# Deformable convolution block followed by a gated mixture-of-experts convolution

A Trainium2 kernel in Tile, and a series of changes to it. Each change is traced through the code, then its result is given.

The `dense` path walks bands of eight output rows: for each image it builds interpolation tables in DRAM (`x_table`, `y_table`), loads them back into `x_wts` and `y_wts`, forms weights, samples with matmuls into PSUM and convolves the samples. Python generators such as `tables`, `pixels` and `conv` interleave the work of several bands and images, and `manual_schedule` keeps the code order on each engine. The `general` path gathers pixels by indirect DMA instead, and `reach` counts the entries of `most` below `REACH` so that a path can be chosen. `layer1` then applies batch norm, Relu and the residual in `prepare`, mixes the expert weights by the gate, and runs the second convolution with `product` and `collect`. Data dependencies on tiles and the release of slots are turned into semaphore waits by the framework.

## The inputs

The reference program's inputs, by name, type and shape:

~~~text
x: float32 [8, 128, 64, 64]
L0_conv_off_w: float32 [27, 128, 3, 3]
L0_conv_off_b: float32 [27]
L0_conv_w: float32 [128, 128, 3, 3]
L0_conv_b: float32 [128]
L0_conv_gamma: float32 [128]
L0_conv_beta: float32 [128]
L1_conv_gate_w: float32 [4, 128]
L1_conv_gate_b: float32 [4]
L1_conv_gate_bias: float32 [4]
L1_conv_expert_w: float32 [4, 128, 128, 3, 3]
L1_conv_expert_b: float32 [4, 128]
L1_conv_shared_w: float32 [128, 128, 3, 3]
L1_conv_shared_b: float32 [128]
~~~

## The kernel

This version passes the check below. Parts that the changes do not touch are left out, as marked.

~~~python
from contextlib import ExitStack
import concourse.bass as bass
import concourse.tile as tile
from concourse import mybir
from concourse._compat import with_exitstack
from concourse.masks import make_identity
F32 = mybir.dt.float32
I32 = mybir.dt.int32
AF = mybir.ActivationFunctionType
ALU = mybir.AluOpType
AX = mybir.AxisListType
PSUM = bass.MemoryType.PSUM
DRAM = bass.MemoryType.DRAM
P = 128
H = W = 64
HW = H * W
HP = WP = H + 2
TAPS = 9
NT = HW // P
CH = 512
NCH = HW // CH
TPC = CH // P
TH = NT // 2
NQ = HP * WP // P
TQ = 4
MARGIN = WP + 1
NE = 4
TOPK = 2
GN_EPS = 1e-5
BN_EPS = 1e-5
REACH = 2
NR = 2 * REACH + 1
T = 4
Q = T + 2 * REACH
HALF = Q * Q
NCOL = 15
NROW = H // T
NB = NROW // 2
GT = 3
NGR = NCOL // GT
M = 3 * T
WB = W + 2
ROWPAD = REACH
NQI = H + 2 * ROWPAD
XSTEP = TAPS * T
YSTEP = TAPS * W
GROW = NR * YSTEP
BLOCK = "block"
OFF_AT = 16
XROW = (NCOL + 1) * T * XSTEP
PLANE = 3 * WB
ROW = 3 * PLANE
# ... lines 53 to 71 left out
):
    nc = tc.nc
    B = x.shape[0]
    const = ctx.enter_context(tc.tile_pool(name="const", bufs=1))
    small = ctx.enter_context(tc.tile_pool(name="small", bufs=2))
    dram = ctx.enter_context(tc.tile_pool(name="dram", bufs=1, space=DRAM))
    gsel = const.tile([P, 32, 4], F32, name="gsel")
# ... lines 79 to 88 left out
    nhalf = const.tile([P, 1], F32, name="nhalf")
    nc.gpsimd.memset(nhalf, -0.5)
    db_sb = const.tile([P, 1], F32, name="db_sb")
    gamma_sb = const.tile([P, 1], F32, name="gamma_sb")
    beta_sb = const.tile([P, 1], F32, name="beta_sb")
    ydram = [dram.tile([P, HW], F32, name=f"yd{b}") for b in range(B)]
    ymv = const.tile([P, 2], F32, name="ymv")
    def rsqrt(dst, var, eps):
        ve = small.tile([P, 1], F32, name="ve")
        nc.vector.tensor_scalar(ve, var, eps, None, ALU.add)
        nc.gpsimd.tensor_tensor(dst, ve, nhalf, ALU.pow)
    def group_affine(ps_s, stats, scale=None, shift=None):
        mv = small.tile([P, 2], F32, name="mv")
        nc.vector.bn_aggr(mv, stats)
        pm = ps_s.tile([P, 4], F32, name="pm", tag="pss")
        nc.tensor.matmul(pm[:, 0:1], lhsT=gsel, rhs=mv[:, 0:1], start=True, stop=True)
        d = small.tile([P, 1], F32, name="d")
        nc.vector.tensor_tensor(d, mv[:, 0:1], pm[:, 0:1], ALU.subtract)
        e = small.tile([P, 1], F32, name="e")
        nc.vector.scalar_tensor_tensor(e, d, d, mv[:, 1:2], ALU.mult, ALU.add)
        pv = ps_s.tile([P, 4], F32, name="pv", tag="pss")
        nc.tensor.matmul(pv[:, 0:1], lhsT=gsel, rhs=e, start=True, stop=True)
        gm = small.tile([P, 1], F32, name="gm")
        nc.vector.tensor_tensor(gm, mv[:, 0:1], d, ALU.subtract)
        if scale is None:
            scale = small.tile([P, 1], F32, name="scale")
            shift = small.tile([P, 1], F32, name="shift")
        rsqrt(scale, pv[:, 0:1], GN_EPS)
        nc.vector.scalar_tensor_tensor(shift, gm, -1.0, scale, ALU.mult, ALU.mult)
        pooled = small.tile([P, 1], F32, name="pooled")
        nc.vector.tensor_tensor(pooled, d, scale, ALU.mult)
        return scale, shift, pooled
    def clear_border(t):
        nc.gpsimd.memset(t[:, 0, :], 0.0)
        nc.gpsimd.memset(t[:, HP - 1, :], 0.0)
        nc.gpsimd.memset(t[:, 1 : HP - 1, 0:1], 0.0)
        nc.gpsimd.memset(t[:, 1 : HP - 1, WP - 1 : WP], 0.0)
    def padded(pool, name):
        t = pool.tile([P, HP, WP], F32, name=name)
        clear_border(t)
        return t
    rowwise = [dram.tile([H, 27, W], F32, name=f"rowwise{b}") for b in range(B)]
    colwise = [dram.tile([TAPS, W, H], F32, name=f"colwise{b}") for b in range(B)]
    tables_y, tables_x = (
        [dram.tile([n], F32, name=f"tab{a}{i}") for i in range(2)]
# ... lines 134 to 136 left out
    steps = const.tile([P, NR], F32, name="steps")
    for r in range(NR):
        nc.gpsimd.memset(steps[:, r : r + 1], float(REACH - r))
    ones_r = const.tile([P, 1], F32, name="ones_r")
# ... lines 141 to 143 left out
    most = const.tile([P, B], F32, name="most")
    pads = [const.tile([P, NQI, W], F32, name=f"pad{i}") for i in range(2)]
    count_i = const.tile([1, 1], I32, name="count_i")
    def dense():
        with ExitStack() as st:
            st.enter_context(tc.manual_schedule())
            a1 = st.enter_context(tc.tile_pool(name="d1", bufs=1))
            a2 = st.enter_context(tc.tile_pool(name="d2", bufs=2))
            a3 = st.enter_context(tc.tile_pool(name="d3", bufs=2))
            a6 = st.enter_context(tc.tile_pool(name="d6", bufs=4))
            ps_c = st.enter_context(tc.tile_pool(name="ps_c", bufs=1, space=PSUM))
            ps_q = st.enter_context(tc.tile_pool(name="ps_q", bufs=3, space=PSUM))
            ps_y = st.enter_context(tc.tile_pool(name="ps_y", bufs=1, space=PSUM))
            picked = [a1.tile([P, NCOL, 2, Q, Q], F32, name=f"picked{i}") for i in range(2)]
# ... lines 158 to 160 left out
            offw_sb = a1.tile([P, TAPS, 32], F32, name="offw_sb")
            nc.gpsimd.memset(offw_sb[:, :, 27:32], 0.0)
            offu_sb = [a1.tile([P, 3, 32], F32, name=f"offu_sb{i}") for i in range(2)]
            offb_sb = a1.tile([P, 1], F32, name="offb_sb")
            nc.gpsimd.memset(offb_sb, 0.0)
            ident = a1.tile([P, P], F32, name="ident")
# ... lines 167 to 171 left out
            nudge = a1.tile([P, 2], F32, name="nudge")
            nc.gpsimd.memset(nudge[:, 0:1], -1.0)
            nc.gpsimd.memset(nudge[:, 1:2], 1.0)
            for i, at in ((0, 0), (1, H - 1)):
                for half in (slice(0, W), slice(W, P)):
                    nc.gpsimd.affine_select(
                        out=nudge[half, i : i + 1], in_=nudge[half, i : i + 1],
# ... lines 179 to 181 left out
            place_i = a1.tile([P, 2], I32, name="place_i")
            place = a1.tile([P, 2], F32, name="place")
            beside = a1.tile([P, 1], F32, name="beside")
# ... lines 185 to 199 left out
            combos = [a1.tile([P, H // 2, W], F32, name=f"combo{i}") for i in range(2)]
# ... lines 201 to 206 left out
            x_wts = [a1.tile([P, XROW], F32, name=f"xwts{i}") for i in range(3)]
            y_wts = [a1.tile([P, T, 3, W, 3], F32, name=f"ywts{i}") for i in range(2)]
            for t in y_wts:
                nc.gpsimd.memset(t, 0.0)
            samples = [a1.tile([P, 31, 3, WB], F32, name=f"samples{i}") for i in range(2)]
            dw_sb = a1.tile([P, TAPS, P], F32, name="dw_sb")
            ystats = a1.tile([P, B, NB + 1, 6], F32, name="ystats")
            ymvs = a1.tile([P, B, 2], F32, name="ymvs")
            count_f = a1.tile([1, 1], F32, name="count_f")
            nc.scalar.activation(count_f, nhalf[0:1], AF.Sigmoid)
            xts, ss, late = {}, {}, []
            bands = [(b, j) for b in range(B) for j in range(NB)]
            def pause(n):
                for _ in range(n):
                    yield
            def load_quarter(b, q):
                if b >= B:
                    return
                rows = slice(16 * q, 16 * q + 16)
                nc.sync.dma_start(
                    out=pads[b % 2][:, ROWPAD + 16 * q : ROWPAD + 16 * q + 16],
                    in_=x[b].rearrange("c (h w) -> c h w", w=W)[:, rows],
                )
            def chunks(b):
                return [
                    pads[b % 2][:, ROWPAD + 8 * c : ROWPAD + 8 * c + 8].rearrange(
                        "p h w -> p (h w)"
                    )
                    for c in range(NCH)
                ]
            means = {}
            def statistics(b):
                if b >= B:
                    return
                stats = small.tile([P, NCH, 6], F32, name="stats")
                for c, part in enumerate(chunks(b)):
                    nc.vector.bn_stats(stats[:, c, :], part)
                    if c == NCH - 1:
                        means[b] = small.tile([P, 2], F32, name="mv")
                        nc.vector.bn_aggr(means[b], stats)
                    yield
            def tables(b):
# ... lines 249 to 254 left out
                pm = ps_c.tile([P, CH], F32, name="pm", tag="pc")
                nc.tensor.matmul(pm[:, 0:1], lhsT=gsel, rhs=mv[:, 0:1], start=True, stop=True)
                yield from pause(2)
                d = small.tile([P, 1], F32, name="d")
                nc.vector.tensor_tensor(d, mv[:, 0:1], pm[:, 0:1], ALU.subtract)
                ev = small.tile([P, 1], F32, name="e")
                nc.vector.scalar_tensor_tensor(ev, d, d, mv[:, 1:2], ALU.mult, ALU.add)
                gm = small.tile([P, 1], F32, name="gm")
                nc.vector.tensor_tensor(gm, mv[:, 0:1], d, ALU.subtract)
                yield BLOCK
                pv = ps_c.tile([P, CH], F32, name="pv", tag="pc")
                nc.tensor.matmul(pv[:, 0:1], lhsT=gsel, rhs=ev, start=True, stop=True)
                yield from pause(2)
                ve = small.tile([P, 1], F32, name="ve")
                nc.vector.tensor_scalar(ve, pv[:, 0:1], GN_EPS, None, ALU.add)
                yield from pause(3)
                scale = small.tile([P, 1], F32, name="scale")
                nc.gpsimd.tensor_tensor(scale, ve, nhalf, ALU.pow)
                yield from pause(8)
                shift = small.tile([P, 1], F32, name="shift")
# ... lines 275 to 285 left out
                om = a1.tile([P, 2, HW // 4], F32, name="om", tag="om")
# ... lines 287 to 310 left out
                def tap(j, kx):
                    if kx == 1 and b:
                        pcs[j] = ps_c.tile([P, CH], F32, name="pc", tag="pc")
                    elif kx == 1:
                        pcs[j] = ps_q.tile([P, 2, CH], F32, name="pq")[:, 0]
# ... lines 316 to 326 left out
                def taken(j):
                    return pcs.pop(j).rearrange("p (t w) -> p t w", w=W)
                def block(j):
                    yield BLOCK
                    for kx in (1, 0, 2):
                        tap(j, kx)
                    yield from pause(2)
# ... lines 334 to 379 left out
                def turned_in(engine, k, outs, parts, v):
                    parts = slice(W + parts.start, W + parts.stop)
                    engine.dma_start(
                        out=raw_off[parts, v, 0].rearrange("p (u h) -> p u h", u=3),
                        in_=colwise[b][k::3].rearrange("s w h -> w s h")[outs],
                    )
                for k in range(3):
                    lo, hi = max(0, k - 1), min(H, H + k - 1)
                    places = [(slice(lo, hi), slice(lo + 1 - k, hi + 1 - k), k)]
                    if k == 2:
                        places.append((slice(0, 1), slice(0, 1), 0))
                    if k == 0:
                        places.append((slice(H - 1, H), slice(H - 1, H), 2))
                    for outs, parts, v in places:
                        nc.sync.dma_start(out=raw_off[parts, v], in_=by_row[outs, 0::2, k])
                        by_column.append((k, outs, parts, v))
                for k, *where in by_column:
                    turned_in(nc.sync if b or k == 0 else nc.gpsimd, k, *where)
                yield from pause(50)
                def moved(side, t, *dims):
                    one = raw_off[sides[side], 0, t, 0:1]
                    step = {"v": [6 * W, 3], "j": [1, W], "u": [W + 1, 3]}
                    return bass.AP(
                        tensor=one.tensor, offset=one.offset - 1,
                        ap=[list(one.ap[0])] + [step[d] for d in dims],
                    )
                def store_x(j0, j1, engine):
                    for w, n, slot in ((0, 2, NCOL * T), (W - 2, 2, NCOL * T + 2), (2, NCOL * T, 0)):
                        engine.dma_start(
                            out=bass.AP(
                                tensor=x_table[b].tensor,
                                offset=x_table[b].offset + j0 * XROW + slot * XSTEP,
                                ap=[[XSTEP, n], [XROW, j1 - j0], [1, XSTEP]],
                            ),
                            in_=dist[W + w : W + w + n, j0 * XSTEP : j1 * XSTEP].rearrange(
                                "p (j k) -> p j k", k=XSTEP
                            ),
                        )
# ... lines 418 to 420 left out
                by_x = dist[sides[1]].rearrange("p (j u v) -> p j u v", v=3, u=3)
                def nudged(parts):
                    for i in range(2):
                        one = raw_off[parts, 2 * i, 0]
                        nc.vector.tensor_scalar(one, one, nudge[parts, i : i + 1], None, ALU.add)
                def distances_y():
                    nc.vector.tensor_copy(by_y, moved(0, 0, "v", "j", "u"))
                    nc.vector.tensor_copy(by_y[:, :, 0, 0], raw_off[sides[0], :, 0, 2 * W])
                    nc.vector.tensor_copy(by_y[:, :, W - 1, 2], raw_off[sides[0], :, 0, W - 1])
                def distances_x():
                    for out_, in_ in (
                        (by_x, moved(1, 0, "j", "u", "v")),
                        (by_x[:, 0, 0], raw_off[sides[1], :, 0, 2 * W]),
                        (by_x[:, W - 1, 2], raw_off[sides[1], :, 0, W - 1]),
                    ):
                        nc.vector.tensor_scalar(out_, in_, in_tile, None, ALU.add)
                if b:
                    nudged(slice(0, P))
                    distances_y()
                    yield from pause(2)
                    distances_x()
                    store_x(0, NROW // 2, nc.sync)
                    store_x(NROW // 2, NROW, nc.sync)
                    yield from pause(2)
                else:
                    nudged(sides[0])
                    distances_y()
                work = a1.tile([P, NR, YSTEP], F32, name="work", tag="om")
                one_of = lambda i: work[0:W, i]
                def tent(i):
                    nc.scalar.activation(
                        one_of(i), dist[0:W], AF.Abs, bias=steps[0:W, i : i + 1]
                    )
                    yield
                    nc.scalar.activation(one_of(i), one_of(i), AF.Relu, bias=1.0, scale=-1.0)
                def other_tent(i):
                    at, d = REACH - i, dist[0:W]
                    nc.vector.tensor_scalar(
                        one_of(i), d, -1.0, float(1 - at), ALU.mult, ALU.add
                    )
                    nc.vector.scalar_tensor_tensor(
                        one_of(i), d, float(1 + at), one_of(i), ALU.add, ALU.min
                    )
                    nc.vector.tensor_scalar(one_of(i), one_of(i), 0.0, None, ALU.max)
# ... lines 465 to 470 left out
                yield from pause(2)
                def store_y(i, n, rows=slice(0, H)):
                    nc.sync.dma_start(
                        out=bass.AP(
# ... lines 475 to 480 left out
                def masked(i):
                    nc.vector.tensor_tensor(work[0:W, i], work[0:W, i], mask, ALU.mult)
                if b:
                    for i in range(NR):
                        yield from tent(i)
                        yield from pause(2)
                        masked(i)
                        yield from pause(2)
                    store_y(0, NR)
                    return
                for i in (3, 4):
                    other_tent(i)
                nudged(sides[1])
                distances_x()
                store_x(0, 2, nc.gpsimd)
                load_x(0, nc.gpsimd)
                for i in (0, 1, 2):
                    for _ in tent(i):
# ... lines 499 to 514 left out
            def load_y(g, k, engine):
                if g >= len(bands):
                    return
                b, j = bands[g]
                h, r = divmod(k, T)
                at = HALF * h + r * Q
                engine.dma_start(
                    out=y_wts[g % 2][at : at + NR * Q, r].rearrange("p a b c -> p (a b c)"),
                    in_=bass.AP(
                        tensor=y_table[b].tensor,
                        offset=y_table[b].offset + (2 * T * j + k) * GROW,
                        ap=[[YSTEP, NR], [0, Q], [1, YSTEP]],
                    ),
                )
            def load_x(g, engine):
                if g >= len(bands):
                    return
                b, j = bands[g]
                for h in range(2):
                    engine.dma_start(
                        out=x_wts[g % 3][HALF * h : HALF * h + HALF],
                        in_=bass.AP(
                            tensor=x_table[b].tensor,
                            offset=x_table[b].offset + (2 * j + h) * XROW,
                            ap=[[0, HALF], [1, XROW]],
                        ),
                    )
            def spread(g, slots=(0, XROW // XSTEP), steps_=(0, 1)):
                if g >= len(bands):
                    return
                part = x_wts[g % 3][:, slots[0] * XSTEP : slots[1] * XSTEP]
                if 0 in steps_:
                    nc.scalar.activation(part, part, AF.Abs, bias=column)
                if 1 in steps_:
                    nc.vector.tensor_scalar(part, part, -1.0, 0.0, ALU.add, ALU.min)
            def pick(g):
                b, j = bands[g]
                for h in range(2):
                    one = pads[b % 2][:, 2 * T * j + T * h : 2 * T * j + T * h + 1, 0:1]
                    nc.vector.tensor_copy(
                        picked[g % 2][:, :, h],
                        bass.AP(
                            tensor=one.tensor, offset=one.offset,
                            ap=[list(one.ap[0]), [T, NCOL], [W, Q], [1, Q]],
                        ),
                    )
            def pixels(g):
                xts[g] = a2.tile([P, NCOL, P], F32, name="xt")
                for c0 in range(0, NCOL, 4):
                    n = min(4, NCOL - c0)
                    pt = ps_c.tile([P, 4, P], F32, name="pt", tag="pc")
# ... lines 566 to 573 left out
            def width(q):
                return GT * T + 2 * (q in (0, NGR - 1))
            def weights(n, engine=nc.vector):
                if n >= len(bands) * NGR:
                    return
                g, q = divmod(n, NGR)
                s = a6.tile([P, M, 3 * (GT * T + 2)], F32, name="s")
                by_x = x_wts[g % 3].rearrange("p (c m x) -> p m c x", m=M, x=3)
                by_y = y_wts[g % 2].rearrange("p r y w x -> p (r y) w x")
                main = GT * T * q
                parts = [(2 * (q == 0), main, 2 + main, GT * T)]
                if q == 0:
                    parts.append((0, NCOL * T, 0, 2))
                if q == NGR - 1:
                    parts.append((GT * T, NCOL * T + 2, W - 2, 2))
                for at, c, w, k in parts:
                    engine.tensor_tensor(
                        s[:, :, 3 * at : 3 * (at + k)].rearrange("p m (c x) -> p m c x", x=3),
                        by_x[:, :, c : c + k], by_y[:, :, w : w + k], ALU.mult,
                    )
                ss[n] = s
            def sample(n):
                g, q = divmod(n, NGR)
                s, wide = ss.pop(n), 3 * width(q)
                pq = ps_q.tile([P, 2, CH], F32, name="pq")
                by_m = pq[:, :, 0 : M * wide].rearrange("p h (m k) -> p h m k", m=M)
                at = 0
                for c in range(GT * q, GT * q + GT):
                    k = 3 * (T + 2 * (c in (0, NCOL - 1)))
                    for h in range(2):
                        rows = slice(HALF * h, HALF * h + HALF)
                        nc.tensor.matmul(
                            by_m[:, h, :, at : at + k],
                            lhsT=xts[g][rows, c],
                            rhs=s[rows, :, at : at + k],
                            start=True, stop=True,
                        )
                    at += k
                t = samples[g % 2]
                one = t[:, 6:7, 0, 0:1]
                first = 0 if q == 0 else 2 + GT * T * q
                nc.scalar.copy(
                    bass.AP(
                        tensor=one.tensor, offset=one.offset + first,
                        ap=[
                            list(one.ap[0]), [M * PLANE, 2], [PLANE, M], [WB + 1, 3],
                            [1, width(q)],
                        ],
                    ),
                    by_m.rearrange("p h m (a x) -> p h m x a", x=3),
                )
# ... lines 625 to 638 left out
            def conv(g):
# ... lines 640 to 644 left out
                for e, (o, n) in enumerate(spans):
                    py = ps_y.tile([P, CH], F32, name="py")[:, 0 : n * W]
# ... lines 647 to 656 left out
                    y = a3.tile([P, CH], F32, name="y")[:, 0 : n * W]
# ... lines 658 to 677 left out
            def reach():
                near = a1.tile([P, B], F32, name="near")
                nc.vector.tensor_scalar(near, most, float(REACH), None, ALU.is_lt)
                pn = ps_c.tile([P, CH], F32, name="pn", tag="pc")[:, 0:B]
                nc.tensor.matmul(pn[0:1], lhsT=ones_r, rhs=near, start=True, stop=True)
                nc.vector.tensor_reduce(count_f, pn[0:1], AX.X, ALU.add)
                nc.vector.tensor_copy(count_i, count_f)
# ... lines 685 to 705 left out
            AHEAD = 3
            for n in range(AHEAD):
                weights(n, nc.vector if n < AHEAD - 1 else nc.gpsimd)
            HALVES = (0, 32), (32, 64)
            load_x(1, nc.gpsimd)
            for k in range(2 * T):
                load_y(1, k, nc.gpsimd)
            load_x(2, nc.gpsimd)
            made, means_of = later, iter(())
            asked = False
            PIXELS, BLOCKS, SPREAD = (0, 1, 5, 6), (2, 3, 4, 7), (1, 3, 5, 7)
            def put_off():
                for f, *args in late:
                    f(*args)
                late.clear()
            def tick():
                nonlocal asked
                if not asked:
                    asked = next(made, None) == BLOCK
            for g in range(len(bands) + 1):
                b, j = bands[g] if g < len(bands) else (B, 0)
                if j == NB - 2:
                    for _ in made:
                        pass
                    asked, made, means_of = True, iter(()), statistics(b + 2)
                turned = pixels(g + 1) if g + 1 < len(bands) else iter(())
                for q in range(NGR):
                    if g < len(bands):
                        if g or q + AHEAD < NGR:
                            weights(g * NGR + q + AHEAD)
                        sample(g * NGR + q)
                        if q == 2:
                            load_x(g + 3, nc.gpsimd)
# ... lines 739 to 741 left out
                    if q == 1:
                        put_off()
                taps = conv(g - 1) if g else iter(())
                twice = 2 if g and bands[g - 1][1] == NB - 1 else 1
                for done, _ in enumerate(taps):
                    part, odd = divmod(done, twice)
                    if odd == 0 and part in PIXELS:
                        next(turned, None)
                    if odd == 0 and part in SPREAD:
                        half, step = divmod(SPREAD.index(part), 2)
                        spread(g + 2, HALVES[half], (step,))
                    if odd == 0 and (j == NB - 2 and part < 6 or j == NB - 1 and part < 2):
                        next(means_of, None)
                    if odd == 0 and j == NB - 1 and part == 2 and b + 2 < B:
                        made = tables(b + 2)
                        next(made)
                    if odd == 0 and part in BLOCKS and asked:
                        asked = False
                        tick()
                    for _ in range(3 + (g < NB) if twice == 1 else 1 + done % 2):
                        tick()
                    if odd == 0 and part == 4:
                        if g + 2 < len(bands):
                            pick(g + 2)
# ... lines 766 to 769 left out
                if g == 0:
                    pick(2)
# ... lines 772 to 777 left out
                if g < len(bands):
                    late.append((close, g))
                xts.pop(g - 1, None)
                if j == 1 and b:
                    nc.vector.bn_aggr(ymvs[:, b - 1], ystats[:, b - 1])
                if (b, j) == (B - 1, 1):
# ... lines 784 to 786 left out
            mstats = a1.tile([P, 6], F32, name="mstats")
            nc.vector.bn_stats(mstats, ymvs[:, :, 0])
            vsum = a1.tile([P, 1], F32, name="vsum")
            nc.vector.tensor_reduce(vsum, ymvs[:, :, 1], AX.X, ALU.add)
# ... lines 791 to 794 left out
    def general():
        with ExitStack() as st:
            a1 = st.enter_context(tc.tile_pool(name="g1", bufs=1))
            a2 = st.enter_context(tc.tile_pool(name="g2", bufs=2))
            gp = st.enter_context(tc.tile_pool(name="gp", bufs=8))
            ap4 = st.enter_context(tc.tile_pool(name="ap4", bufs=4))
            gdram = st.enter_context(tc.tile_pool(name="gdram", bufs=1, space=DRAM))
            ps_s = st.enter_context(tc.tile_pool(name="ps_s", bufs=1, space=PSUM))
            ps_o = st.enter_context(tc.tile_pool(name="ps_o", bufs=1, space=PSUM))
            ps_x = st.enter_context(tc.tile_pool(name="ps_x", bufs=1, space=PSUM))
            ps_t = st.enter_context(tc.tile_pool(name="ps_t", bufs=2, space=PSUM))
            ps_y = st.enter_context(tc.tile_pool(name="ps_y", bufs=2, space=PSUM))
            ystats = a1.tile([P, B * NCH, 6], F32, name="ystats")
            ident = a1.tile([P, P], F32, name="ident")
            make_identity(nc, ident)
            offw_sb = a1.tile([P, TAPS, 27], F32, name="offw_sb")
# ... lines 811 to 815 left out
            base = a1.tile([P, NT, 27], F32, name="base")
            gi = a1.tile([P, NT, 3, 3], I32, name="gi", tag="fl_i")
            bb = a1.tile([P, 27], F32, name="bb")
# ... lines 819 to 825 left out
            gj = a1.tile([P, NT, 3, 3], I32, name="gj", tag="fl_i")
# ... lines 827 to 836 left out
            tables = [gdram.tile([MARGIN + HP * WP, 4 * P], F32, name=f"table{i}") for i in range(2)]
            views = [t.rearrange("r (s c) -> r s c", c=P) for t in tables]
            rest = HP * WP - NQ * P
            zeros = a1.tile([MARGIN, P], F32, name="zeros")
# ... lines 841 to 849 left out
            dw_sb = a1.tile([P, TAPS, P], F32, name="dw_sb")
            nc.sync.dma_start(out=dw_sb, in_=dw)
            def prepare(b, made):
# ... lines 853 to 856 left out
                stats = small.tile([P, NCH, 6], F32, name="stats")
# ... lines 858 to 864 left out
                wts = a2.tile([P, NT, TAPS, 4], F32, name="wts")
                idx = a2.tile([P, NT, TAPS], I32, name="idx")
                for h in range(2):
                    po = ps_o.tile([P, TH, 27], F32, name="po")
                    for c in range(TH // TPC):
                        pc = ps_o.tile([27, CH], F32, name="pc")
# ... lines 871 to 880 left out
                        oc = a2.tile([27, CH], F32, name="oc", bufs=1)
# ... lines 882 to 888 left out
                    om = a1.tile([P, TH, 27], F32, name="om")
# ... lines 890 to 894 left out
                    fl_i = a1.tile([P, TH, 18], I32, name="fl_i")
                    nc.vector.tensor_copy(fl_i, pos)
                    fl = a1.tile([P, TH, 18], F32, name="fl")
                    nc.vector.tensor_copy(fl, fl_i)
                    up = a1.tile([P, TH, 18], F32, name="up")
# ... lines 900 to 904 left out
                    lin = a1.tile([P, TH, TAPS], F32, name="lin")
# ... lines 906 to 909 left out
                    wy = a1.tile([P, TH, 18], F32, name="wy")
# ... lines 911 to 923 left out
                for q in range(0, NQ, TQ):
                    n = min(TQ, NQ - q)
                    tq = a2.tile([P, TQ, P], F32, name="tq")
                    for q4 in range(0, n, 4):
                        n4 = min(4, n - q4)
                        px = ps_x.tile([P, 4, P], F32, name="px")
# ... lines 930 to 940 left out
            def sample(b, wts, idx, between):
                for g in range(NCH):
                    py = ps_y.tile([P, CH], F32, name="py")
                    for k in range(TAPS):
                        pt = ps_t.tile([P, TPC, P], F32, name="pt")
                        for j in range(TPC):
                            t = g * TPC + j
                            quad = gp.tile([P, 4 * P], F32, name="quad")
                            nc.gpsimd.indirect_dma_start(
                                out=quad,
                                out_offset=None,
                                in_=tables[b % 2],
                                in_offset=bass.IndirectOffsetOnAxis(ap=idx[:, t, k : k + 1], axis=0),
                            )
                            acc = ap4.tile([P, P], F32, name="acc")
                            nc.scalar.activation(
                                acc, quad[:, 0:P], AF.Copy, scale=wts[:, t, k, 0:1]
                            )
                            for s in range(1, 4):
                                nc.vector.scalar_tensor_tensor(
                                    acc, quad[:, s * P : (s + 1) * P], wts[:, t, k, s : s + 1], acc,
                                    ALU.mult, ALU.add,
                                )
                            nc.tensor.transpose(pt[:, j, :], acc, ident)
                        val = ap4.tile([P, CH], F32, name="val", bufs=2)
                        nc.scalar.copy(val, pt.rearrange("p j c -> p (j c)"))
                        nc.tensor.matmul(
                            py, lhsT=dw_sb[:, k, :], rhs=val, start=(k == 0), stop=(k == TAPS - 1)
                        )
                    y = a2.tile([P, CH], F32, name="yg")
                    nc.scalar.activation(y, py, AF.Identity, bias=db_sb)
                    nc.vector.bn_stats(ystats[:, b * NCH + g, :], y)
                    nc.sync.dma_start(out=ydram[b][:, g * CH : (g + 1) * CH], in_=y)
                    next(between, None)
                    next(between, None)
# ... lines 976 to 978 left out
            for b in range(B):
                between = prepare(b + 1, made) if b + 1 < B else iter(())
                sample(b, *made.pop(b), between)
                for _ in between:
                    pass
            nc.vector.bn_aggr(ymv, ystats)
    def layer1():
        yscale = small.tile([P, 1], F32, name="yscale")
        rsqrt(yscale, ymv[:, 1:2], BN_EPS)
        nc.vector.tensor_tensor(yscale, yscale, gamma_sb, ALU.mult)
        yshift = small.tile([P, 1], F32, name="yshift")
        nc.vector.tensor_tensor(yshift, ymv[:, 0:1], yscale, ALU.mult)
        nc.vector.tensor_tensor(yshift, beta_sb, yshift, ALU.subtract)
        with ExitStack() as st:
            st.enter_context(tc.manual_schedule())
            b1 = st.enter_context(tc.tile_pool(name="b1", bufs=1))
            b2 = st.enter_context(tc.tile_pool(name="b2", bufs=2))
            ps_s = st.enter_context(tc.tile_pool(name="ps_s", bufs=1, space=PSUM))
            ps_m = st.enter_context(tc.tile_pool(name="ps_m", bufs=7, space=PSUM))
            NG = 4
            TR = H // 2 // NG
            ident = b1.tile([P, P], F32, name="ident")
# ... lines 1001 to 1005 left out
            lower = b1.tile([P, NE, NE], F32, name="lower")
            nc.gpsimd.memset(lower, 1.0)
            nc.gpsimd.affine_select(
                out=lower, in_=lower, compare_op=ALU.is_gt, fill=0.0, base=0,
                pattern=[[1, NE], [-1, NE]], channel_multiplier=0,
            )
            pad2 = padded(b1, "pad2")
            loaded = {}
            inside = [t[:, ROWPAD : ROWPAD + H].rearrange("p h w -> p (h w)") for t in pads]
            x1s = inside[0], b1.tile([P, HW], F32, name="x1")
            xts = inside[1], b1.tile([P, HW], F32, name="xt")
            def load(b):
                if b >= B:
                    return
                x1, xt = x1s[b % 2], xts[b % 2]
                for q in range(4):
                    part = slice(q * HW // 4, (q + 1) * HW // 4)
                    nc.sync.dma_start(out=x1[:, part], in_=ydram[b][:, part])
                    nc.sync.dma_start(out=xt[:, part], in_=x[b, :, part])
                loaded[b] = x1, xt
            load(0)
            sw_sb = b1.tile([P, TAPS, P], F32, name="sw_sb")
            ew_sb = b1.tile([P, NE, TAPS, P], F32, name="ew_sb")
            gw_sb = b1.tile([P, NE], F32, name="gw_sb")
            gb_sb = b1.tile([P, NE], F32, name="gb_sb")
            gbias_sb = b1.tile([P, NE], F32, name="gbias_sb")
            eb_sb = b1.tile([P, NE], F32, name="eb_sb")
            sb_sb = b1.tile([P, 1], F32, name="sb_sb")
            for t, src in (
                (gw_sb, gate_w), (gb_sb, gate_b.partition_broadcast(P)),
                (gbias_sb, gate_bias.partition_broadcast(P)), (eb_sb, expert_b), (sb_sb, shared_b),
                (sw_sb, shared_w),
            ):
                nc.sync.dma_start(out=t, in_=src)
            for e in range(NE):
                nc.sync.dma_start(out=ew_sb[:, e], in_=expert_w[:, e])
            load(1)
            experts = ew_sb.rearrange("p e (y x) o -> p e y x o", x=3)
            shared = sw_sb.rearrange("p (y x) o -> p y x o", x=3)
            def prepare(b, made):
                x1, xt = loaded.pop(b)
                stats = small.tile([P, NCH, 6], F32, name="stats")
                for c in range(NCH + 2):
                    if c < NCH:
                        y = x1[:, c * CH : (c + 1) * CH]
                        nc.scalar.activation(y, y, AF.Relu, bias=yshift, scale=yscale)
                        adder = nc.gpsimd if b or c % 2 == 0 else nc.vector
                        adder.tensor_tensor(y, y, xt[:, c * CH : (c + 1) * CH], ALU.add)
                    if c > 1:
                        nc.vector.bn_stats(
                            stats[:, c - 2, :], x1[:, (c - 2) * CH : (c - 1) * CH]
                        )
                    yield
                mv = small.tile([P, 2], F32, name="mv")
                nc.vector.bn_aggr(mv, stats)
                yield
                pm = ps_s.tile([P, 4], F32, name="pm", tag="pss")
                nc.tensor.matmul(pm[:, 0:1], lhsT=gsel, rhs=mv[:, 0:1], start=True, stop=True)
                yield
                d = small.tile([P, 1], F32, name="d")
                nc.vector.tensor_tensor(d, mv[:, 0:1], pm[:, 0:1], ALU.subtract)
                ev = small.tile([P, 1], F32, name="e")
                nc.vector.scalar_tensor_tensor(ev, d, d, mv[:, 1:2], ALU.mult, ALU.add)
                gm = small.tile([P, 1], F32, name="gm")
                nc.vector.tensor_tensor(gm, mv[:, 0:1], d, ALU.subtract)
                yield
                pv = ps_s.tile([P, 4], F32, name="pv", tag="pss")
                nc.tensor.matmul(pv[:, 0:1], lhsT=gsel, rhs=ev, start=True, stop=True)
                yield
                scale = small.tile([P, 1], F32, name="scale")
                rsqrt(scale, pv[:, 0:1], GN_EPS)
                yield
                shift = small.tile([P, 1], F32, name="shift")
                nc.vector.scalar_tensor_tensor(shift, gm, -1.0, scale, ALU.mult, ALU.mult)
                pooled = small.tile([P, 1], F32, name="pooled")
                nc.vector.tensor_tensor(pooled, d, scale, ALU.mult)
                inv = small.tile([P, 1], F32, name="inv")
                nc.vector.reciprocal(inv, scale)
                def normalise(c):
                    nc.scalar.activation(
                        pad2[:, 1 + 8 * c : 9 + 8 * c, 1 : W + 1],
                        x1[:, c * CH : (c + 1) * CH].rearrange("p (h w) -> p h w", w=W),
                        AF.Identity, bias=shift, scale=scale,
                    )
                yield
                pg = ps_s.tile([P, NE], F32, name="pg", tag="pss")
# ... lines 1092 to 1096 left out
                score = small.tile([P, NE], F32, name="score")
# ... lines 1098 to 1101 left out
                biased = small.tile([P, NE], F32, name="biased")
# ... lines 1103 to 1105 left out
                ahead = small.tile([P, NE, NE], F32, name="ahead")
                nc.vector.tensor_tensor(ahead, others, mine, ALU.is_equal)
                nc.vector.tensor_tensor(ahead, ahead, lower, ALU.mult)
                more = small.tile([P, NE, NE], F32, name="more")
# ... lines 1110 to 1113 left out
                rank = small.tile([P, NE], F32, name="rank")
                nc.vector.tensor_reduce(rank, ahead, AX.X, ALU.add)
                wd = small.tile([P, NE], F32, name="wd")
                nc.vector.scalar_tensor_tensor(
                    wd, rank, TOPK - 0.5, score, ALU.is_lt, ALU.mult
                )
                tot = small.tile([P, 1], F32, name="tot")
                nc.vector.tensor_reduce(tot, wd, AX.X, ALU.add)
                nc.vector.reciprocal(tot, tot)
                nc.vector.tensor_scalar(wd, wd, tot, None, ALU.mult)
                mb = small.tile([P, NE], F32, name="mb")
                nc.vector.tensor_tensor(mb, eb_sb, wd, ALU.mult)
                bmix = small.tile([P, 1], F32, name="bmix")
                nc.vector.tensor_reduce(bmix, mb, AX.X, ALU.add)
                nc.vector.scalar_tensor_tensor(bmix, bmix, sb_sb, gm, ALU.add, ALU.add)
                normalise(3)
                yield
                vs = [b1.tile([P, 4 * TR, WP], F32, name="v", bufs=6) for _ in range(NG)]
                def transform(g, which, engine):
                    v, r = vs[g], 2 * TR * g
                    even = pad2[:, r + 2 : r + 2 * TR + 2 : 2]
                    odd = pad2[:, r + 1 : r + 2 * TR + 1 : 2]
                    if which == 1:
                        engine.tensor_tensor(v[:, 2 * TR : 3 * TR], odd, even, ALU.add)
                    elif which == 2:
                        engine.tensor_tensor(v[:, 3 * TR :], even, odd, ALU.subtract)
                    else:
                        engine.tensor_tensor(
                            v[:, 0 : 2 * TR], pad2[:, r : r + 2 * TR],
                            pad2[:, r + 2 : r + 2 * TR + 2], ALU.subtract,
                        )
                wmix = b2.tile([P, 3, 3, P], F32, name="wmix")
                u1 = b2.tile([P, 3, P], F32, name="u1")
                u2 = b2.tile([P, 3, P], F32, name="u2")
                if b == 0:
                    for c in range(4, NCH):
                        normalise(c)
                    transform(0, 1, nc.gpsimd)
                    transform(0, 2, nc.gpsimd)
                for kx in range(3) if b == 0 else (slice(0, 3),):
                    part = wmix[:, :, kx]
                    for e in range(NE):
                        nc.vector.scalar_tensor_tensor(
                            part, experts[:, e, :, kx], wd[:, e : e + 1],
                            part if e else shared[:, :, kx], ALU.mult, ALU.add,
                        )
                        if b:
                            normalise(4 + e)
                            yield
                    if b or kx == 1:
                        nc.vector.scalar_tensor_tensor(
                            wmix[:, 1, 1], ident, inv, wmix[:, 1, 1], ALU.mult, ALU.add
                        )
                    nc.vector.tensor_tensor(u2[:, kx], part[:, 0], part[:, 2], ALU.add)
                    nc.vector.tensor_tensor(u1[:, kx], u2[:, kx], part[:, 1], ALU.add)
                    nc.vector.tensor_tensor(u2[:, kx], u2[:, kx], part[:, 1], ALU.subtract)
                    if kx == 0:
                        transform(0, 0, nc.vector)
                    yield
                made[b] = vs, (wmix[:, 0], u1, u2, wmix[:, 2]), bmix
                for g in range(NG):
                    if b or g:
                        transform(g, 1, nc.vector)
                        transform(g, 2, nc.vector)
                        yield
                        transform(g, 0, nc.vector)
                        yield
            made, todo = {}, []
# ... lines 1182 to 1184 left out
            for b in range(B):
                load(b + 2)
                ahead_of = prepare(b + 1, made) if b + 1 < B else iter(())
                vs, us, bmix = made.pop(b)
                for g in range(NG):
                    yo = b2.tile([P, TR, 2, W], F32, name="yo")
                    part = {}
                    def collect(j, pc, g=g, b=b, yo=yo, part=part, bmix=bmix):
                        if j == 1:
                            part["t"] = b2.tile([P, TR, W], F32, name="t1")
                            nc.scalar.activation(part["t"], pc, AF.Identity, bias=bmix, scale=0.5)
                        elif j == 2:
                            for name, sign in (("s", 0.5), ("d", -0.5)):
                                part[name] = b2.tile([P, TR, W], F32, name=name + "12")
# ... lines 1199 to 1203 left out
                        else:
# ... lines 1205 to 1209 left out
                            )
                    def product(j, kx, pc):
                        rows = {
                            0: slice(0, 2 * TR, 2), 1: slice(2 * TR, 3 * TR),
# ... lines 1214 to 1221 left out
                    if b == g == 0:
                        pcs = {j: ps_m.tile([P, TR, W], F32, name="pc") for j in order}
# ... lines 1224 to 1226 left out
                    for j in order:
                        pc = pcs.get(j)
                        if pc is None:
                            pc = ps_m.tile([P, TR, W], F32, name="pc")
# ... lines 1231 to 1250 left out
def kernel(**inputs):
# ... lines 1252 to 1279 left out
    for name, v in laid:
        v = _np.ascontiguousarray(v)
        arrays[f"in_{name}_dram"] = v
        args.append(
            nc.dram_tensor(
# ... lines 1285 to 1287 left out
    args.append(
        nc.dram_tensor(
# ... lines 1290 to 1297 left out
~~~

## The check

Each version is built for the chip and then run in the instruction-level simulator with its race detector on. The run must end, and the outputs must be finite and agree with the reference within bounds. A version can fail by a data race (a PSUM bank conflict among them), a semaphore race, a deadlock, NaN or inf, wrong values, a read of memory that it has not written, or a refusal by the build. The simulator fills memory that was never written with NaN and refuses most reads of bytes that still belong to an earlier tile. Tile gives a tile its slot at its first write; tiles of one tag take their slots in the order in which the code first writes them, while other ready work may be reordered; a deadlock over slots is found when the kernel is built.

## Change 1, to the kernel above

~~~diff
--- before.py
+++ after.py
@@ -1013,16 +1013,17 @@
             loaded = {}
             inside = [t[:, ROWPAD : ROWPAD + H].rearrange("p h w -> p (h w)") for t in pads]
             x1s = inside[0], b1.tile([P, HW], F32, name="x1")
-            xts = inside[1], b1.tile([P, HW], F32, name="xt")
+            xt0 = inside[1]
             def load(b):
                 if b >= B:
                     return
-                x1, xt = x1s[b % 2], xts[b % 2]
+                x1 = x1s[b % 2]
                 for q in range(4):
                     part = slice(q * HW // 4, (q + 1) * HW // 4)
                     nc.sync.dma_start(out=x1[:, part], in_=ydram[b][:, part])
-                    nc.sync.dma_start(out=xt[:, part], in_=x[b, :, part])
-                loaded[b] = x1, xt
+                    if b == 0:
+                        nc.sync.dma_start(out=xt0[:, part], in_=x[b, :, part])
+                loaded[b] = x1
             load(0)
             sw_sb = b1.tile([P, TAPS, P], F32, name="sw_sb")
             ew_sb = b1.tile([P, NE, TAPS, P], F32, name="ew_sb")
@@ -1043,22 +1044,40 @@
             experts = ew_sb.rearrange("p e (y x) o -> p e y x o", x=3)
             shared = sw_sb.rearrange("p (y x) o -> p y x o", x=3)
             def prepare(b, made):
-                x1, xt = loaded.pop(b)
+                x1 = loaded.pop(b)
                 stats = small.tile([P, NCH, 6], F32, name="stats")
-                for c in range(NCH + 2):
-                    if c < NCH:
-                        y = x1[:, c * CH : (c + 1) * CH]
-                        nc.scalar.activation(y, y, AF.Relu, bias=yshift, scale=yscale)
-                        adder = nc.gpsimd if b or c % 2 == 0 else nc.vector
-                        adder.tensor_tensor(y, y, xt[:, c * CH : (c + 1) * CH], ALU.add)
-                    if c > 1:
-                        nc.vector.bn_stats(
-                            stats[:, c - 2, :], x1[:, (c - 2) * CH : (c - 1) * CH]
-                        )
-                    yield
+                if b == 0:
+                    for c in range(NCH + 2):
+                        if c < NCH:
+                            part = slice(c * CH, (c + 1) * CH)
+                            y = x1[:, part]
+                            nc.scalar.activation(y, y, AF.Relu, bias=yshift, scale=yscale)
+                            adder = nc.gpsimd if c % 2 == 0 else nc.vector
+                            adder.tensor_tensor(y, y, xt0[:, part], ALU.add)
+                        if c > 1:
+                            nc.vector.bn_stats(
+                                stats[:, c - 2, :], x1[:, (c - 2) * CH : (c - 1) * CH]
+                            )
+                else:
+                    for q in range(4):
+                        part = slice(q * HW // 4, (q + 1) * HW // 4)
+                        nc.scalar.activation(
+                            x1[:, part], x1[:, part], AF.Relu, bias=yshift, scale=yscale
+                        )
+                        nc.gpsimd.dma_start(
+                            out=x1[:, part], in_=x[b, :, part], accum_op=ALU.add
+                        )
+                        if b > 1:
+                            yield
+                    if b > 1:
+                        yield
+                    for c in range(NCH):
+                        nc.vector.bn_stats(stats[:, c, :], x1[:, c * CH : (c + 1) * CH])
+                        yield
                 mv = small.tile([P, 2], F32, name="mv")
                 nc.vector.bn_aggr(mv, stats)
-                yield
+                for _ in range(7 if b == 1 else 1):
+                    yield
                 pm = ps_s.tile([P, 4], F32, name="pm", tag="pss")
                 nc.tensor.matmul(pm[:, 0:1], lhsT=gsel, rhs=mv[:, 0:1], start=True, stop=True)
                 yield
@@ -1121,11 +1140,12 @@
                 nc.vector.tensor_reduce(tot, wd, AX.X, ALU.add)
                 nc.vector.reciprocal(tot, tot)
                 nc.vector.tensor_scalar(wd, wd, tot, None, ALU.mult)
-                mb = small.tile([P, NE], F32, name="mb")
-                nc.vector.tensor_tensor(mb, eb_sb, wd, ALU.mult)
                 bmix = small.tile([P, 1], F32, name="bmix")
-                nc.vector.tensor_reduce(bmix, mb, AX.X, ALU.add)
-                nc.vector.scalar_tensor_tensor(bmix, bmix, sb_sb, gm, ALU.add, ALU.add)
+                def mix_biases():
+                    mb = small.tile([P, NE], F32, name="mb")
+                    nc.vector.tensor_tensor(mb, eb_sb, wd, ALU.mult)
+                    nc.vector.tensor_reduce(bmix, mb, AX.X, ALU.add)
+                    nc.vector.scalar_tensor_tensor(bmix, bmix, sb_sb, gm, ALU.add, ALU.add)
                 normalise(3)
                 yield
                 vs = [b1.tile([P, 4 * TR, WP], F32, name="v", bufs=6) for _ in range(NG)]
@@ -1148,8 +1168,8 @@
                 if b == 0:
                     for c in range(4, NCH):
                         normalise(c)
-                    transform(0, 1, nc.gpsimd)
-                    transform(0, 2, nc.gpsimd)
+                else:
+                    mix_biases()
                 for kx in range(3) if b == 0 else (slice(0, 3),):
                     part = wmix[:, :, kx]
                     for e in range(NE):
@@ -1166,10 +1186,15 @@
                         )
                     nc.vector.tensor_tensor(u2[:, kx], part[:, 0], part[:, 2], ALU.add)
                     nc.vector.tensor_tensor(u1[:, kx], u2[:, kx], part[:, 1], ALU.add)
+                    if kx == 0:
+                        transform(0, 1, nc.vector)
                     nc.vector.tensor_tensor(u2[:, kx], u2[:, kx], part[:, 1], ALU.subtract)
                     if kx == 0:
+                        transform(0, 2, nc.vector)
                         transform(0, 0, nc.vector)
                     yield
+                if b == 0:
+                    mix_biases()
                 made[b] = vs, (wmix[:, 0], u1, u2, wmix[:, 2]), bmix
                 for g in range(NG):
                     if b or g:
~~~

The change drops the `xt` tile, adds `x` into `x1` by accumulating DMAs for every image but the first, and regroups the `bmix` and `transform` work in `prepare`. Two things are to be checked: whether each accumulating DMA into `x1` falls between the Relu and the `bn_stats` of its bytes, and whether `mix_biases` writes `bmix` before `collect` reads it.

For `b` above 0, each of four passes writes 1024 columns, `x1[:, part]`, with the Relu on ScalarE and then issues the `nc.gpsimd.dma_start` with `accum_op=ALU.add` on the same columns. The Trainium skill's page "DMA: Bandwidth & Descriptors" gives accumulation to the GpSimd queue and states that it reads its destination and writes it later. The framework makes that DMA wait for the Relu, and makes each `bn_stats`, which all stand below the four passes, wait for its completion. The quarters are disjoint. `load(b + 2)`, the buffer's next writer, stands just above `made.pop(b)`, and `made[b]` is set below the `normalise` calls, so the accumulated bytes are safe.

`mix_biases()` stands under `else:` above the weight loop for `b` above 0, and under `if b == 0:` below it, so it runs once per image. Both calls precede `made[b] = vs, (wmix[:, 0], u1, u2, wmix[:, 2]), bmix`. `collect` receives `bmix` from `made.pop(b)`, so its read follows the last VectorE write and waits for it.

Verdict: it passes the check.

Result: the version passed the check.

## Change 2, on top of change 1

This one passes the check and is taken as given; a later change starts from it.

~~~diff
--- before.py
+++ after.py
@@ -395,7 +395,7 @@
                         by_column.append((k, outs, parts, v))
                 for k, *where in by_column:
                     turned_in(nc.sync if b or k == 0 else nc.gpsimd, k, *where)
-                yield from pause(50)
+                yield from pause(36 if b else 50)
                 def moved(side, t, *dims):
                     one = raw_off[sides[side], 0, t, 0:1]
                     step = {"v": [6 * W, 3], "j": [1, W], "u": [W + 1, 3]}
@@ -734,8 +734,6 @@
                         if g or q + AHEAD < NGR:
                             weights(g * NGR + q + AHEAD)
                         sample(g * NGR + q)
-                        if q == 2:
-                            load_x(g + 3, nc.gpsimd)
                         if q in (2, 3):
                             for k in range(T * (q - 2), T * (q - 1)):
                                 load_y(g + 2, k, nc.gpsimd)
@@ -747,6 +745,8 @@
                     part, odd = divmod(done, twice)
                     if odd == 0 and part in PIXELS:
                         next(turned, None)
+                    if odd == 0 and part == 2:
+                        load_x(g + 3, nc.gpsimd)
                     if odd == 0 and part in SPREAD:
                         half, step = divmod(SPREAD.index(part), 2)
                         spread(g + 2, HALVES[half], (step,))
@@ -768,6 +768,7 @@
                 for _ in turned:
                     pass
                 if g == 0:
+                    load_x(3, nc.gpsimd)
                     pick(2)
                     for slots in HALVES:
                         spread(1, slots)
@@ -1203,6 +1204,9 @@
                         yield
                         transform(g, 0, nc.vector)
                         yield
+                        if b == 0:
+                            yield
+                            yield
             made, todo = {}, []
             first = prepare(0, made)
             while 0 not in made:
~~~

## Change 3, to the kernel above

~~~diff
--- before.py
+++ after.py
@@ -1121,7 +1121,7 @@
                 nc.vector.tensor_reduce(tot, wd, AX.X, ALU.add)
                 nc.vector.reciprocal(tot, tot)
                 nc.vector.tensor_scalar(wd, wd, tot, None, ALU.mult)
-                mb = small.tile([P, NE], F32, name="mb")
+                mb = small.tile([P, NE], F32, name="mb", bufs=1)
                 nc.vector.tensor_tensor(mb, eb_sb, wd, ALU.mult)
                 bmix = small.tile([P, 1], F32, name="bmix")
                 nc.vector.tensor_reduce(bmix, mb, AX.X, ALU.add)
~~~

The change gives the `mb` tile in `prepare` one slot instead of the two that `small` provides by default. Two things are to be checked: whether the `tensor_reduce` into `bmix` has read one image's `mb` before the next image's `mb` is written, and whether the wait for that slot can be met in the order that `manual_schedule` keeps.

`prepare` writes `mb` in `nc.vector.tensor_tensor(mb, eb_sb, wd, ALU.mult)` and reads it in `nc.vector.tensor_reduce(bmix, mb, AX.X, ALU.add)`. Only the `bmix` tile call lies between them, and no `yield`, so each image's pair is emitted together. The Trainium skill's page "VectorE: DVE Perf Modes" says that a read after a write on the same engine needs a semaphore; the framework tracks that edge on the tile. The next image's `mb` is a new tile that needs the same 16 bytes per partition, and it gets them only after the release that depends on this reduce. The old products have been read by then.

The wait that one slot adds is therefore from one image's multiply to the previous image's reduce. Both are VectorE instructions, and `manual_schedule` keeps the reduce ahead of that multiply. The reduce needs its own `mb` and one of the two `bmix` slots, and neither depends on a later `mb`. The added wait points backward along one queue and closes no circle.

Verdict: it passes the check.

Result: the version passed the check.

## Change 4, on top of change 2

~~~diff
--- before.py
+++ after.py
@@ -434,17 +434,8 @@
                         (by_x[:, W - 1, 2], raw_off[sides[1], :, 0, W - 1]),
                     ):
                         nc.vector.tensor_scalar(out_, in_, in_tile, None, ALU.add)
-                if b:
-                    nudged(slice(0, P))
-                    distances_y()
-                    yield from pause(2)
-                    distances_x()
-                    store_x(0, NROW // 2, nc.sync)
-                    store_x(NROW // 2, NROW, nc.sync)
-                    yield from pause(2)
-                else:
-                    nudged(sides[0])
-                    distances_y()
+                nudged(sides[0])
+                distances_y()
                 work = a1.tile([P, NR, YSTEP], F32, name="work", tag="om")
                 one_of = lambda i: work[0:W, i]
                 def tent(i):
@@ -482,6 +473,12 @@
                     nc.vector.tensor_tensor(work[0:W, i], work[0:W, i], mask, ALU.mult)
                 if b:
                     for i in range(NR):
+                        if i == NR - 1:
+                            nudged(sides[1])
+                            distances_x()
+                            store_x(0, NROW // 2, nc.sync)
+                            store_x(NROW // 2, NROW, nc.sync)
+                            yield from pause(2)
                         yield from tent(i)
                         yield from pause(2)
                         masked(i)
@@ -745,8 +742,6 @@
                     part, odd = divmod(done, twice)
                     if odd == 0 and part in PIXELS:
                         next(turned, None)
-                    if odd == 0 and part == 2:
-                        load_x(g + 3, nc.gpsimd)
                     if odd == 0 and part in SPREAD:
                         half, step = divmod(SPREAD.index(part), 2)
                         spread(g + 2, HALVES[half], (step,))
@@ -768,7 +763,6 @@
                 for _ in turned:
                     pass
                 if g == 0:
-                    load_x(3, nc.gpsimd)
                     pick(2)
                     for slots in HALVES:
                         spread(1, slots)
~~~

The change moves the later images' `distances_x` and `store_x` to the last `tent` step, and removes the `load_x(g + 3)` and `load_x(3)` calls from the band loop. Two things are to be checked: whether `raw_off[sides[1]]` keeps its offsets until the delayed `distances_x`, and whether `x_wts[g % 3]` holds band `g`'s own rows of `x_table` when `spread` and `weights` use it.

`distances_x` now runs after four rounds of `tent` and `masked`. Those rounds write only `work[0:W, i]`, and `tent` reads `dist[0:W]`. `raw_off` is refilled by a later `tables` generator, and the loop `for _ in made:` at `j == NB - 2` exhausts this one before `made = tables(b + 2)` at `j == NB - 1`. The offsets are still there.

`x_wts` holds three tiles, used as `x_wts[g % 3]`. The diff takes out `load_x(3, nc.gpsimd)` and `load_x(g + 3, nc.gpsimd)`, which refilled them; the printed calls that remain pass 0, 1 and 2 and precede the band loop. Band 3 thus meets `x_wts[0]` as band 0 left it, filled from rows 0 and 1 of image 0's table, where its own rows `2 * j + h` are 6 and 7. At `g` = 1, `spread(g + 2, ...)` applies `AF.Abs` and `ALU.min` in place to that old content, and `weights` multiplies it into `s`. Band 8, the first of image 1, uses `x_wts[2]`, filled from image 0's table. From band 3 on the samples are finite but interpolated with weights made from another band's rows.

Verdict: it gives wrong values.

Result: the version gave wrong values.

~~~text
output 0 (8, 128, 64, 64): relative error 4.519e-01 (under 2e-2 is asked for); farthest at (1, 14, 9, 57): 5.931662559509277 for -2.8413283824920654
~~~
